# A change to a kernel

A Trainium2 kernel in raw Bass. Each change is traced through the code before it is run; then its result is given, and at the end why.

## The inputs

From the reference program:

~~~python
kernel_name = 'mk_seq_preln_d1_jaxref_r4_a006e2'
~~~

The reference program's inputs, by name, type and shape:

~~~text
L0_attn_x: float32 [2, 2048, 256]
L0_attn_wq: float32 [256, 256]
L0_attn_bq: float32 [256]
L0_attn_wk: float32 [256, 256]
L0_attn_bk: float32 [256]
L0_attn_wv: float32 [256, 256]
L0_attn_bv: float32 [256]
L0_attn_wo: float32 [256, 256]
L0_attn_bo: float32 [256]
L0_attn_w3d: float32 [3, 256]
L0_attn_b3d: float32 [3]
L0_ffn_gate_w: float32 [8, 256]
L0_ffn_gate_bias: float32 [8]
L0_ffn_w1: float32 [8, 256, 256]
L0_ffn_w3: float32 [8, 256, 256]
L0_ffn_w2: float32 [8, 256, 256]
L0_ffn_sw1: float32 [512, 256]
L0_ffn_sw3: float32 [512, 256]
L0_ffn_sw2: float32 [256, 512]
~~~

## The kernel

This version passes the check below. Parts that the changes do not touch are left out, as marked.

~~~python
import concourse.bass as bass
from concourse import mybir
from contextlib import ExitStack
P = 128
NB, S, D = 2, 2048, 256
NT = NB * S // P
TB = S // P
GT = 4
GB = TB // GT
KC = D // P
NX, TOPK = 8, 2
XW = D + NX
PW = 4 + NX
MW = XW + PW
VW = 2 * XW + 2
TRI = sum(S - P * k for k in range(TB))
KR = 32
NR = P
ONE_Q, ONE_K = 27, 29
NQ = 4
N_H, N_LH, N_LL, N_FQ, N_POS = 2, 4, 7, 14, 15
N_ACT, N_DVE = 10, 2
N_P = TB - GT + 2
N_LO = 4
NE = 8
NG = NT // GT
NS = 512
# ... lines 28 to 33 stand in the diff
MEAN, RSTD, FIRST, HOME, W1, DW = range(D, RW)
NYS = 4
H = 16
SCALE = 1.0 / (D // H) ** 0.5
EPS = 1e-5
f32 = mybir.dt.float32
f32r = mybir.dt.float32r
bf16 = mybir.dt.bfloat16
i32 = mybir.dt.int32
u32 = mybir.dt.uint32
ALU = mybir.AluOpType
ACT = mybir.ActivationFunctionType
AX = mybir.AxisListType
def wide_tile(T, i):
    return flat(T[:, bass.ds(i, 1), 0:XW])
def flat(ap):
    return ap.rearrange("p a n -> p (a n)")
def tile_of(T, i):
    return flat(T[:, bass.ds(i, 1), 0:D])
def attention_and_experts(nc, x, wv, bv, woT, bo, w3dT, b3d, gateT, gate_bias, wT, sw13T, sw2T, out):
    x_v = x.rearrange("b (t p) d -> p (b t) d", p=P)
    out_v = out.rearrange("b (t p) d -> p (b t) d", p=P)
    xs = nc.dram_tensor("slots_in", (NSLOT * P, RW), f32, kind="Internal").ap()
    ys = nc.dram_tensor("token_out", ((TOPK * NT + NSLOT) * P, D), f32, kind="Internal").ap()
    xs_p = xs.rearrange("(i p) d -> p i d", p=P)
    ys_p = ys.rearrange("(n p) d -> p n d", p=P)
    outer = ExitStack()
    X = outer.enter_context(nc.sbuf_tensor("X", [P, NT, XW], f32))
    st1 = outer.enter_context(nc.sbuf_tensor("st1", [P, NT, 6], f32))
    mv1 = outer.enter_context(nc.sbuf_tensor("mv1", [P, NT, 2], f32))
    ident = outer.enter_context(nc.sbuf_tensor("ident", [P, P], f32))
    eps_col = outer.enter_context(nc.sbuf_tensor("eps_col", [P, 1], f32))
    std1 = outer.enter_context(nc.sbuf_tensor("std1", [P, NT], f32))
    rstd1 = outer.enter_context(nc.sbuf_tensor("rstd1", [P, NT], f32))
    table = outer.enter_context(nc.sbuf_tensor("table", [P, 1], f32))
    before = outer.enter_context(nc.sbuf_tensor("before", [P, P], bf16))
# ... lines 70 to 73 left out
    tile_id = outer.enter_context(nc.sbuf_tensor("tile_id", [P, NSLOT], f32))
# ... lines 75 to 88 left out
    sw2_hi = outer.enter_context(nc.sbuf_tensor("sw2_hi", [P, MC, D], f32r))
    sw2_raw, sw2_lo = whole_and_low("sw2", [P, MC, D])
# ... lines 91 to 94 left out
    with ExitStack() as first:
        def of_choice(name, shape, dt=f32):
            return first.enter_context(nc.sbuf_tensor(name, shape, dt))
        of_choice("ahead_of_choice", [P, N_AT])
        logit = of_choice("logit", [P, NT, NX])
        score = of_choice("score", [P, NT, NX])
        pick = [of_choice(f"pick{k}", [P, NT, NX]) for k in range(TOPK)]
# ... lines 102 to 106 left out
    with ExitStack() as ctx:
        def sb(name, shape, dt=f32):
            return ctx.enter_context(nc.sbuf_tensor(name, shape, dt))
        def sem(name):
            return ctx.enter_context(nc.semaphore(name))
# ... lines 112 to 121 left out
        shift = sb("shift", [P, XW])
        w3_sq = sb("w3_sq", [P, KC, 3])
        reach = sb("reach", [P, 3])
# ... lines 125 to 127 left out
        no_row = sb("no_row", [P, NSLOT])
        one_zero = sb("one_zero", [P, TB, 2])
        st = sb("st", [P, TB, 6])
        mv = sb("mv", [P, TB, 2])
        std = sb("std", [P, TB])
        rstd = sb("rstd", [P, TB])
        VO = sb("VO", [P, TB, VW], f32r)
        pos = sb("pos", [P, TB, 3])
        pmax = sb("pmax", [P, 1])
        pbits = sb("pbits", [P, 1], i32)
        magic = sb("magic", [P, 1])
        hsum = sb("hsum", [P, TB, 3])
        l = sb("l", [P, TB, 3])
        terms = sb("terms", [P, TB, 9])
        t3 = sb("t3", [P, TB, 3])
        t3b = sb("t3b", [P, TB, 3])
        nrm = sb("nrm", [P, TB, 2])
        nrm2 = sb("nrm2", [P, TB, 2, 2])
        rden = sb("rden", [P, GT])
        with ExitStack() as first:
            def early(name, shape):
                return first.enter_context(nc.sbuf_tensor(name, shape, f32))
            wv_raw = early("wv_raw", [P, KC, D])
            woT_raw = early("woT_raw", [P, KC, D])
            FQ = early("FQ", [P, TB, P // KR, KR])
            FK = early("FK", [P, TB, P // KR, KR])
            wo_raw = early("wo_raw", [P, KC, D])
            bv_all = early("bv_all", [P, 2, KC, P])
            WoG = early("WoG", [P, KC, NX])
        E_hi = sb("E_hi", [P, NE, 512], f32r)
        E_lo = sb("E_lo", [P, NE, 512], f32r)
# ... lines 159 to 165 stand in the diff
        O_ps = (bank[4:8], bank[0:4])
        Q_ps = bank[0:4]
        N_ps = bank[4:8]
        s_x = [sem(f"s_x_group{g}") for g in range(GB)]
        s_zero = sem("s_zero")
        s_wv = sem("s_wv")
        s_wo = sem("s_wo")
        s_w3 = sem("s_w3")
        s_bcol = sem("s_bcol")
        s_b3 = sem("s_b3")
        s_bo = sem("s_bo")
        s_wst = sem("s_wst")
        s_wmv = sem("s_wmv")
        s_wot = sem("s_wot")
        s_wor = sem("s_wor")
        s_wog = sem("s_wog")
        s_wogr = sem("s_wogr")
        s_xg = sem("s_xg")
        s_st1 = sem("s_st1")
        s_mv1 = sem("s_mv1")
        s_xn0 = sem("s_xn0")
        s_t0 = sem("s_t0")
        s_h0 = sem("s_h0")
        s_lgc = sem("s_lgc")
        s_w = [sem(f"s_w{k}") for k in range(2)]
        s_shi = sem("s_shi")
        s_gate = sem("s_gate")
        s_std0 = sem("s_std0")
        s_rstd0 = sem("s_rstd0")
        s_re = sem("s_re")
        s_ex0 = sem("s_ex0")
# ... lines 197 to 202 left out
        s_cps = sem("s_cps")
# ... lines 204 to 214 left out
        s_xtl = sem("s_xtl")
# ... lines 216 to 222 left out
        s_c = sem("s_c")
        s_w3q = sem("s_w3q")
        s_rps = sem("s_rps")
        s_reach = sem("s_reach")
# ... lines 227 to 244 left out
        def shared_piece(w):
# ... lines 246 to 248 left out
            tiles = slice((w - n) * MC // 2, (w - n + 1) * MC // 2)
# ... lines 250 to 281 left out
        def _(sp):
# ... lines 283 to 291 left out
            for i in range(0, NSLOT, 9):
                w = min(9, NSLOT - i)
# ... lines 294 to 303 left out
        def _(pool):
# ... lines 305 to 312 left out
            pool.iota(no_row[:, :], pattern=[[P, NSLOT]], base=TOPK * NT * P, channel_multiplier=1,
# ... lines 314 to 318 left out
            for b in range(NB):
# ... lines 320 to 334 left out
                def add_shift(tiles):
                    for t in tiles:
                        pool.tensor_tensor(tile_of(X, b * TB + t), tile_of(X, b * TB + t), shift[:, 0:D], ALU.add)\
# ... lines 338 to 352 left out
                if b == 0:
                    pool.wait_ge(s_c, 1)
                    pool.wait_ge(s_bo, 16)
                    pool.tensor_tensor(shift[:, 0:D], shift[:, 0:D], bo_all[:, :], ALU.add).then_inc(s_shift, 1)
# ... lines 357 to 374 left out
                logits = X[:, b * TB:(b + 1) * TB, D:XW]
                pool.tensor_tensor(logits, logits, shift[:, D:XW].unsqueeze(1).to_broadcast([P, TB, NX]), ALU.add)\
# ... lines 377 to 383 left out
                if b == 0:
# ... lines 385 to 391 left out
                    pool.iota(tile_id[:, :], pattern=[[P, NSLOT]], base=0, channel_multiplier=0,
# ... lines 393 to 397 left out
        def _(act):
# ... lines 399 to 406 left out
            act.dma_start(bo_all[:, :], bo.rearrange("(a n) -> a n", a=1).to_broadcast([P, D])).then_inc(s_bo, 16)
            act.wait_ge(s_const, 11)
            act.activation(table[:, :], eps_col[:, :], ACT.Sqrt)
            for b in range(NB):
                def deviation(g0, n):
                    tiles = slice(g0 * GT, (g0 + n) * GT)
                    act.wait_ge(s_mv, TB * b + (g0 + n) * GT)
                    act.activation(std[:, tiles], mv[:, tiles, 1], ACT.Sqrt, bias=eps_col[:, 0:1]).then_inc(s_std, n)
                def group_hi(g):
                    for c in range(KC):
                        act.wait_ge(s_T, KC * (b * GB + g) + c + 1)
                        act.activation(XT_hi[:, g % 2, c, :], T_ps[g % 2][c][:, :], ACT.Copy).then_inc(s_xth, 1)
                def value_hi(g, j):
                    t = g * GT + j
                    act.wait_ge(s_vps[j % 2], 2 * (b * GB + g) + j // 2 + 1)
                    if g < GB - 1:
                        act.activation(X[:, b * TB + t, D:XW], V_ps[j][:, XW + 4:MW], ACT.Copy)
                    act.activation(VO[:, t, 0:XW], V_ps[j][:, 0:XW], ACT.Copy, scale=rstd[:, t:t + 1])\
                       .then_inc(s_voh, 1)
                group_hi(0)
                if b == 0:
                    deviation(0, 1)
                    group_hi(1)
                    for c in range(KC):
                        act.wait_ge(s_Mps, c + 1)
                        act.activation(M_hi[:, c, 0:XW], M_ps[c][:, 0:XW], ACT.Copy).then_inc(s_chi, 1)
                else:
                    deviation(0, GB)
                for g in range(GB):
                    if g + 1 < GB:
                        if b > 0 or g > 0:
# ... lines 438 to 452 stand in the diff
                                   ACT.Copy, scale=-2.0).then_inc(s_fka, 1)
                act.wait_ge(s_fz, 4 * (b + 1))
                act.wait_ge(s_f, N_POS * b + N_H)
                act.activation(FK[:, :, 0, 0:3], terms[:, :, 0:3], ACT.Copy, scale=-2.0).then_inc(s_fka, 1)
                act.activation(FQ[:, :, 0, 0:3], terms[:, :, 0:3], ACT.Copy).then_inc(s_fka, 1)
                key_terms(3, 2, 0)
                value_hi(GB - 1, 0)
                act.wait_ge(s_pos, N_P * b + N_P - 1)
                act.activation(X[:, b * TB + TB - GT:b * TB + TB, D:XW], P_ps[:, :, 4:PW], ACT.Copy).then_inc(s_xg, 1)
                act.wait_ge(s_f, N_POS * b + N_LH)
                key_terms(9, 3, 3)
                value_hi(GB - 1, 1)
                act.wait_ge(s_f, N_POS * b + N_LL)
                key_terms(18, 3, 6)
                value_hi(GB - 1, 2)
                value_hi(GB - 1, 3)
                act.wait_ge(s_part, 2)
                def turn_out(n):
                    kind, g = TURNS[n]
                    act.wait_ge(s_ft, len(TURNS) * b + n + 1)
                    if kind == "Q":
                        act.activation(QT[0:NR, columns(g)], F_ps[n % 4][0:NR, :], ACT.Copy).then_inc(s_fr, 1)
                    else:
                        act.activation(KTh[0:NR, columns(g)], F_ps[n % 4][0:NR, :], ACT.Copy,
                                       scale=part[0:NR, 0:1]).then_inc(s_fr, 1)
                        act.activation(KTl[0:NR, columns(g)], F_ps[n % 4][0:NR, :], ACT.Copy,
                                       scale=part[0:NR, 1:2]).then_inc(s_fr, 1)
                for n in range(N_FIRST):
                    if n not in BY_DVE:
                        turn_out(n)
                def high_part(n):
# ... lines 484 to 486 left out
                    act.activation(E_hi[:, n % NE, 0:w], blk, ACT.Copy).then_inc(s_eh_act, 1)
                def shared_hi(w):
                    raw, hi, _ = shared_piece(w)
                    act.wait_ge(s_w[w // (2 * KC)], 16)
                    act.activation(hi, raw, ACT.Copy).then_inc(s_shi, 1)
                rows = n = 0
                for half in halves:
                    for kt in range(GT * half[-1] + GT):
# ... lines 495 to 499 left out
                        act.activation(row, row, ACT.Sqrt).then_inc(s_dist, 1)
                    rows += GT * half[-1] + GT
                    if b + 1 == NB and rows == NROW:
                        act.wait_ge(s_mv1, TB)
                        act.activation(std1[:, 0:TB], mv1[:, 0:TB, 1], ACT.Sqrt, bias=eps_col[:, 0:1])\
                           .then_inc(s_std0, 1)
                    act.wait_ge(s_dist, b * NROW + rows)
                    for Q in half:
                        for kt in range(GT * Q + GT):
                            blk = block_of(Q, kt)[0]
                            act.activation(blk, blk, ACT.Exp, scale=-SCALE).then_inc(s_exp, 1)
# ... lines 511 to 522 left out
            act.activation(table[:, :], eps_col[:, :], ACT.Sqrt)
            for G in range(2):
                for c in range(KC):
                    act.wait_ge(s_t0, KC * G + c + 1)
                    act.activation(XT2_hi[:, G, c, :], N_ps[KC * G + c][:, :], ACT.Copy).then_inc(s_h0, 1)
        @block.vector
        def _(dve):
            dve.sem_inc(s_xtl, 2 * KC)
# ... lines 531 to 556 left out
            def group_lo(b, g):
                for c in range(KC):
                    dve.wait_ge(s_xth, KC * (b * GB + g) + c + 1)
                    dve.tensor_tensor(XT_lo[:, g % 2, c, :], T_ps[g % 2][c][:, :],
                                      XT_hi[:, g % 2, c, :].bitcast(f32), ALU.subtract).then_inc(s_xtl, 1)
            dve.wait_ge(s_const, 11)
            dve.tensor_copy(VO[:, :, XW:XW + 2], one_zero[:, :, :]).then_inc(s_M, 1)
# ... lines 564 to 581 left out
            dve.tensor_copy(M_hi[:, :, XW:MW], w3_raw[:, :, :]).then_inc(s_w3c, 1)
            dve.tensor_tensor(w3_sq[:, :, :], w3_raw[:, :, 0:3], w3_raw[:, :, 0:3], ALU.mult).then_inc(s_w3q, 1)
            dve.wait_ge(s_w3c, 2)
            dve.tensor_tensor(M_lo[:, :, XW:MW], w3_raw[:, :, :], M_hi[:, :, XW:MW].bitcast(f32), ALU.subtract)\
# ... lines 586 to 589 left out
            for c in range(KC):
                dve.wait_ge(s_chi, c + 1)
                dve.tensor_tensor(M_lo[:, c, 0:XW], M_ps[c][:, 0:XW], M_hi[:, c, 0:XW].bitcast(f32), ALU.subtract)\
                   .then_inc(s_M, 1)
            over_std(0, 0, 1)
            def scale_of_positions():
                dve.wait_ge(s_reach, 1)
                dve.wait_ge(s_b3, 16)
                dve.tensor_reduce(most[:, 0:1], reach[:, :], AX.X, ALU.max).then_inc(s_magic, 1)
# ... lines 599 to 601 left out
                dve.tensor_tensor(pmax[:, :], most[:, 0:1], most[:, 1:2], ALU.add).then_inc(s_magic, 1)
# ... lines 603 to 608 left out
            for b in range(NB):
                def value_lo(g, j):
                    t = g * GT + j
                    dve.wait_ge(s_voh, b * TB + t + 1)
                    dve.scalar_tensor_tensor(out=VO[:, t, XW + 2:VW], in0=V_ps[j][:, 0:XW], scalar=rstd[:, t:t + 1],
                                             in1=VO[:, t, 0:XW].bitcast(f32), op0=ALU.mult,
                                             op1=ALU.subtract).then_inc(s_vol, 1)
                for g in range(GB):
# ... lines 617 to 625 left out
                    for j in range(GT):
# ... lines 627 to 630 left out
                        dve.scalar_tensor_tensor(out=pos[:, t, :], in0=V_ps[j][:, XW:XW + 3], scalar=rstd[:, t:t + 1],
                                                 in1=b3_all[:, :], op0=ALU.mult, op1=ALU.add).then_inc(s_pos, 1)
# ... lines 633 to 646 left out
                dve.tensor_tensor(last, last, b3_all[:, :].unsqueeze(1).to_broadcast([P, GT, 3]), ALU.add)\
# ... lines 648 to 651 left out
                put(dve.tensor_scalar(hsum[:, :, :], pos[:, :, :], magic[:, 0:1], None, ALU.add))
# ... lines 653 to 662 left out
                put(dve.scalar_tensor_tensor(out=t3b[:, :, :], in0=h, scalar=2.0, in1=l[:, :, :],
                                             op0=ALU.mult, op1=ALU.add))
# ... lines 665 to 668 left out
                put(dve.tensor_reduce(nrm[:, :, 0], t3[:, :, :], AX.X, ALU.add))
# ... lines 670 to 672 left out
                put(dve.tensor_reduce(nrm[:, :, 1], t3b[:, :, :], AX.X, ALU.add))
# ... lines 674 to 708 left out
                def finish(Q, j):
# ... lines 710 to 715 left out
                    dve.reciprocal(rden[:, j:j + 1], O_ps[Q % 2][j][:, XW:XW + 1]).then_inc(s_rd, 1)
# ... lines 717 to 720 left out
                    dve.scalar_tensor_tensor(out=wide_tile(X, t), in0=O_ps[Q % 2][j][:, 0:XW], scalar=rden[:, j:j + 1],
                                             in1=wide_tile(X, t), op0=ALU.mult, op1=ALU.add).then_inc(s_x1, 1)
# ... lines 723 to 734 left out
                PK = [pick[k][:, 0:TB, :] for k in range(TOPK)]
# ... lines 736 to 741 left out
                def choice_of_batch0(n):
                    if n == 16:
# ... lines 744 to 747 left out
                        done(dve.tensor_tensor(L, X[:, 0:TB, D:XW], over_e(rstd1), ALU.mult))
# ... lines 749 to 751 left out
                    if n == 21:
# ... lines 753 to 755 left out
                        done(dve.tensor_reduce(red[:, 0:TB], TM, AX.X, ALU.add))
                        done(dve.reciprocal(red2[:, 0:TB], red[:, 0:TB]))
                    if n == 22:
                        done(dve.tensor_tensor(SC, TM, over_e(red2), ALU.mult))
                        done(dve.tensor_tensor(BI, SC, over_t(gbias), ALU.add))
# ... lines 761 to 764 left out
                    if n == 28:
                        done(dve.tensor_tensor(PK[0], over_t(rank), over_e(red2), ALU.is_equal))
                        done(dve.tensor_scalar(X[:, 0:TB, FIRST], red2[:, 0:TB], -1.0, float(NX), ALU.mult, ALU.add))
                        done(dve.scalar_tensor_tensor(out=BI, in0=PK[0], scalar=-3.0e38, in1=BI,
                                                      op0=ALU.mult, op1=ALU.add))
# ... lines 770 to 773 left out
                    if n == 31:
                        done(dve.tensor_tensor(PK[1], over_t(rank), over_e(red2), ALU.is_equal))
                        done(dve.tensor_tensor(CH, PK[0], PK[1], ALU.add))
                    if n == 32:
                        done(dve.tensor_tensor(TM, PK[1], SC, ALU.mult))
                        done(dve.tensor_reduce(X[:, 0:TB, W1], TM, AX.X, ALU.add))
                    if n == 33:
                        done(dve.tensor_tensor(TM, PK[0], SC, ALU.mult))
                        done(dve.tensor_reduce(X[:, 0:TB, DW], TM, AX.X, ALU.add))
# ... lines 783 to 828 left out
        def _(pe):
            pe.sem_inc(s_eb, NE)
            pe.wait_ge(s_const, 11)
            def group_transpose(b, g):
                G = b * GB + g
                pe.wait_ge(s_x[g], 16 * b + 16)
                for c in range(KC):
                    pe.wait_ge(s_xtl, KC * G + c + 1)
# ... lines 837 to 840 left out
            def positions(b):
                g = GB - 1
                G = b * GB + g
                pe.wait_ge(s_xtl, KC * G + 3 * KC)
                for j in range(GT):
                    tok = slice(j * P, (j + 1) * P)
                    for c in range(KC):
                        hi, lo = XT_hi[:, g % 2, c, tok], XT_lo[:, g % 2, c, tok]
                        pe.matmul(P_ps[:, j, :], hi, M_hi[:, c, XW:MW], start=(c == 0), stop=False)
                        pe.matmul(P_ps[:, j, :], hi, M_lo[:, c, XW:MW], start=False, stop=False)
                        mm = pe.matmul(P_ps[:, j, :], lo, M_hi[:, c, XW:MW], start=False, stop=(c == KC - 1))
                mm.then_inc(s_pps, 1)
            def values(b, g, tiles):
                G = b * GB + g
                pe.wait_ge(s_xtl, KC * G + 3 * KC)
                for j in tiles:
                    pe.wait_ge(s_vol, GT * G + j + 1)
                    tok = slice(j * P, (j + 1) * P)
                    w = MW if g < GB - 1 else XW
# ... lines 860 to 880 left out
            for c in range(KC):
                mm = pe.matmul(w3_ps, mean_of[:, :], w3_raw[:, c, :], start=(c == 0), stop=(c == KC - 1))
            mm.then_inc(s_w3m, 1)
            group_transpose(0, 1)
            value_weights(1)
            pe.wait_ge(s_wor, 1)
            pe.wait_ge(s_w3c, 1)
            for cd in range(KC):
                for cn in range(KC):
                    mm = pe.matmul(wog_ps[:, cd * NX:(cd + 1) * NX], wo_raw[:, cn, cd * P:(cd + 1) * P],
                                   w3_raw[:, cn, 4:PW], start=(cn == 0), stop=(cn == KC - 1))
            mm.then_inc(s_wog, 1)
            pe.wait_ge(s_wogr, 1)
            for ci in range(KC):
                for cd in range(KC):
                    mm = pe.matmul(M_ps[ci][:, D:XW], wv_raw[:, cd, ci * P:(ci + 1) * P], WoG[:, cd, :],
                                   start=(cd == 0), stop=(cd == KC - 1))
                mm.then_inc(s_Mps, 1)
            def constants():
                pe.wait_ge(s_bv, 2)
                for cd in range(KC):
                    pe.matmul(c_ps, bv_all[:, 0, cd, :], woT_raw[:, cd, :], start=(cd == 0), stop=(cd == KC - 1))
                for cd in range(KC):
                    pe.matmul(g_ps, bv_all[:, 0, cd, :], WoG[:, cd, :], start=(cd == 0), stop=False)
                for cn in range(KC):
                    mm = pe.matmul(g_ps, bv_all[:, 1, cn, :], w3_raw[:, cn, 4:PW], start=False, stop=(cn == KC - 1))
                mm.then_inc(s_cps, 1)
                pe.wait_ge(s_w3q, 1)
                for c in range(KC):
                    mm = pe.matmul(reach_ps, mean_of[:, :], w3_sq[:, c, :], start=(c == 0), stop=(c == KC - 1))
                mm.then_inc(s_rps, 1)
# ... lines 912 to 929 stand in the diff
                            pe.wait_ge(s_x1, b * TB + GT + j + 1)
                            values(b, 0, [j])
                    else:
                        if g + 1 < GB:
                            group_transpose(b, g + 1)
                        else:
                            positions(b)
                        values(b, g, range(GT))
                def copied(n):
                    pe.wait_ge(s_fr, N_ACT * b + copied_by_act(n))
                    pe.wait_ge(s_frd, N_DVE * b + copied_by_dve(n))
                def turn(n):
                    kind, g = TURNS[n]
                    pe.wait_ge(s_f, N_POS * b + (N_FQ if kind == "Q" else N_POS))
                    pe.wait_ge(s_fka, 5 * b + 5)
                    if n >= 4:
                        copied(n - 3)
                    F = FQ if kind == "Q" else FK
                    for j in range(GT):
                        mm = pe.transpose(F_ps[n % 4][0:NR, j * P:(j + 1) * P],
                                          F[:, g * GT + j, :, :].rearrange("p a n -> p (a n)"), ident[:, :])
                    mm.then_inc(s_ft, 1)
                for n in range(N_FIRST):
                    turn(n)
                first = len(halves[0])
                need = {(0, 0): 2, (1, 0): 3, (1, GT): 4, (2, 0): 6, (2, 2 * GT): 7, (3, 3 * GT): 8}
                for n, (Q, kt) in enumerate(sq_blocks):
                    if n < NQ:
                        pe.wait_ge(s_vol, GT + TB * b + TB - GT + n + 1)
                    if (Q, kt) in need:
                        copied(need[Q, kt])
# ... lines 961 to 968 left out
                for n, (Q, kt) in enumerate(blocks):
# ... lines 970 to 985 left out
                    for qt in range(q0, GT * Q + GT):
                        j = qt - GT * Q
                        if kt == 0:
                            pe.wait_ge(s_x1, b * TB + GT * Q + j + 1)
                        cols = slice((qt - q0) * P, (qt - q0 + 1) * P)
                        pe.matmul(O_ps[Q % 2][j][:, 0:XW + 2], E_hi[:, n % NE, cols], VO[:, kt, 0:XW + 2],
                                  start=(kt == 0), stop=False)
                        pe.matmul(O_ps[Q % 2][j][:, 0:XW], E_hi[:, n % NE, cols], VO[:, kt, XW + 2:VW],
                                  start=False, stop=False)
                        mm = pe.matmul(O_ps[Q % 2][j][:, 0:XW + 2], E_lo[:, n % NE, cols], VO[:, kt, 0:XW + 2],
                                       start=False, stop=(kt == qt))
                        if kt == qt and j < GT - 1:
                            mm.then_inc(s_acc, 1)
                    mm.then_inc(s_eb, 1)
    with ExitStack() as ctx:
        def sb(name, shape, dt=f32):
            return ctx.enter_context(nc.sbuf_tensor(name, shape, dt))
        def sem(name):
            return ctx.enter_context(nc.semaphore(name))
        mv, std, rstd = mv1, std1, rstd1
        XT_hi, XT_lo = XT2_hi, XT2_lo
        with ExitStack() as first:
            first.enter_context(nc.sbuf_tensor("rows_turned", [P, 3, 2 * KC * GT * P], f32))
            sg = first.enter_context(nc.sbuf_tensor("sg", [P, 2, GT * P], f32))
            h_hi = first.enter_context(nc.sbuf_tensor("h_hi", [P, 2, GT * P], f32r))
            with nc.sbuf_tensor("hf", [P, 2, GT * P], f32) as hf:
                pass
            h_lo = first.enter_context(nc.sbuf_tensor("h_lo", [P, 2, GT * P], f32r))
        XS = sb("XS", [P, 4, RW])
        XSN = sb("XSN", [P, 2, D])
        sr = sb("sr", [P, 2, D])
        hr = sb("hr", [P, 2, D])
        hT_hi = sb("hT_hi", [P, 2, KC, P], f32r)
# ... lines 1019 to 1027 stand in the diff
        upto = sb("upto", [P, NX, NT])
        passed = sb("passed", [P, NSLOT, NX])
        is_first = sb("is_first", [P, NSLOT])
        back = sb("back", [P, NSLOT])
        home = sb("home", [P, NSLOT])
        to_row = sb("to_row", [P, NSLOT], u32)
        by_weight = sb("by_weight", [P, NSLOT])
        slot = [sb(f"slot{k}", [P, NT], u32) for k in range(TOPK)]
        n_i = sb("n_i", [P, NX], i32)
        n_j = sb("n_j", [P, NX], i32)
        n_f = sb("n_f", [P, NX])
        ends = sb("ends", [P, NX])
        base = sb("base", [P, NX])
        which = sb("which", [P, NSLOT])
        expert = sb("expert", [P, NSLOT], i32)
        with nc.sbuf_tensor("W_hi", [P, KC, NX, 3 * D], f32r) as W_hi:
            with nc.sbuf_tensor("W_raw", [P, KC, NX, 3 * D], f32) as W_raw:
                pass
            with nc.sbuf_tensor("W_lo", [P, KC, NX, 3 * D], f32r) as W_lo:
                pass
        YG = sb("YG", [P, NT, TOPK, D])
        sb("W_rest", [P, 2 * KC * NX * 3 * D - NT * TOPK * D])
        bank = [ctx.enter_context(nc.psum_tensor(f"bank{i}", [P, 512], f32)) for i in range(8)]
        C_ps = (bank[1][:, 0:NT * NX], bank[1][:, NT * NX:2 * NT * NX])
        T_ps, G_ps, U_ps, Z_ps = bank[0:2], bank[2:4], bank[4:6], bank[6:8]
        XT_ps, S_ps, HT_ps, Y_ps = bank[0:2], bank[2:4], bank[4:6], bank[6:8]
        s_home = sem("f_home")
        s_std = sem("f_std")
        s_rstd = sem("f_rstd")
        s_xn = sem("f_xn")
        s_T = sem("f_T")
        s_xth = sem("f_xth")
        s_xtl = sem("f_xtl")
        s_g = sem("f_g")
        s_u = sem("f_u")
        s_sg = sem("f_sg")
        s_hf = sem("f_hf")
        s_hh = sem("f_hh")
        s_hl = sem("f_hl")
# ... lines 1067 to 1072 stand in the diff
        s_slot = sem("f_slot")
        s_sc = [sem(f"f_sc{g}") for g in range(NG)]
        s_cols = sem("f_cols")
        s_sel = sem("f_sel")
        s_sn = sem("f_sn")
        s_wr = sem("f_wr")
        s_wrh = sem("f_wrh")
        s_wrl = sem("f_wrl")
        s_xs = [sem(f"f_xs{i}") for i in range(4)]
        s_xsT = sem("f_xsT")
        s_xsh = sem("f_xsh")
        s_xsl = sem("f_xsl")
        s_s1 = sem("f_s1")
        s_sr = sem("f_sr")
        s_hr = sem("f_hr")
        s_hT = sem("f_hT")
        s_hTh = sem("f_hTh")
        s_hTl = sem("f_hTl")
        s_s2 = sem("f_s2")
        s_ys = sem("f_ys")
        s_yst = [sem(f"f_yst{i}") for i in range(NYS)]
        s_yg = [sem(f"f_yg{g}") for g in range(NG)]
        s_meta = sem("f_meta")
        s_mt = sem("f_mt")
        s_y = sem("f_y")
        s_yy = sem("f_yy")
        s_out = sem("f_out")
        N_XTL = KC
        N_TURNED = 2
        N_EARLY = 4
        HALF = 6
        def place(G):
            return G % 2 if G < HALF else (G - HALF) % 2
        def group_to_add(n):
            return {2: [0], 3: [1], 4: [2], 5: [3, 4], 6: [5], 7: [6]}.get(n - MC * HALF, [])
        def pairs_to_add(n):
            return {1: [0], 2: [1], 3: [2], 4: [3, 4], 5: [5], 6: [6], 7: [7]}.get(n - MC * HALF, [])
        def rows_back(v):
            return 16 * len(range(v, NSLOT, NYS))
        block = ctx.enter_context(nc.Block())
        @block.sync
        def _(sp):
# ... lines 1115 to 1118 left out
            for g in range(NG):
                sp.wait_ge(s_sc[g], 16 * TOPK * GT)
            for k in range(4):
                sp.dma_start(XS[:, k, :], xs_p[:, k, :]).then_inc(s_xs[k], 16)
            for i in range(4, NSLOT):
# ... lines 1124 to 1128 left out
            for g in range(NG):
                for k in range(TOPK):
# ... lines 1131 to 1138 left out
        def _(pool):
# ... lines 1140 to 1144 left out
            def scatter(t, k):
                pool.indirect_dma_start(out=xs,
                                        out_offset=bass.IndirectOffsetOnAxis(ap=slot[k][:, t:t + 1], axis=0),
                                        in_=X[:, t, 0:RW], in_offset=None).then_inc(s_sc[t // GT], 16)
# ... lines 1149 to 1155 left out
            for t in range(GT, NT):
                if t % GT == 0 and t >= 2 * GT:
                    pool.wait_ge(s_sc[t // GT - 2], 16 * TOPK * GT)
                for k in range(TOPK):
                    scatter(t, k)
            def meta_of(i):
# ... lines 1162 to 1164 left out
                pool.tensor_tensor(home[:, i:i + 1], back[:, i:i + 1], row[:, HOME:HOME + 1], ALU.add).then_inc(s_meta, 1)
                pool.tensor_tensor(by_weight[:, i:i + 1], is_first[:, i:i + 1], row[:, DW:DW + 1], ALU.mult)\
                    .then_inc(s_meta, 1)
                pool.wait_ge(s_meta, 2 * i + 2)
                pool.tensor_copy(to_row[:, i:i + 1], home[:, i:i + 1]).then_inc(s_mt, 1)
                pool.tensor_tensor(by_weight[:, i:i + 1], by_weight[:, i:i + 1], row[:, W1:W1 + 1], ALU.add)\
# ... lines 1171 to 1174 left out
            for i in range(NSLOT):
                if i + 3 < NSLOT:
# ... lines 1177 to 1182 left out
        def _(act):
            act.sem_inc(s_ys, 2)
            act.sem_inc(s_xth, N_TURNED * KC)
            act.activation(std[:, TB:NT], mv[:, TB:NT, 1], ACT.Sqrt, bias=eps_col[:, 0:1]).then_inc(s_std, 1)
            act.activation(table[:, :], eps_col[:, :], ACT.Exp)
            def group_hi(G):
                for c in range(KC):
                    act.wait_ge(s_T, KC * G + c + 1)
                    act.activation(XT_hi[:, place(G), c, :], T_ps[c][:, :], ACT.Copy).then_inc(s_xth, 1)
# ... lines 1192 to 1196 left out
            def chunk_hi(n):
# ... lines 1198 to 1200 left out
                act.activation(h_hi[:, n % 2, :], hf[:, n % 2, :], ACT.Copy).then_inc(s_hh, 1)
            def shared(groups):
                for G in groups:
                    for n in range(MC * G, MC * G + MC):
                        gate_silu(n)
                        chunk_hi(n)
                        if n % MC == 2 and G + 1 in groups and G + 1 >= N_TURNED:
                            group_hi(G + 1)
                        w = n - MC
                        if w == 0:
                            act.wait_ge(s_wr, 16 * NX)
                        if 0 <= w < KC * NX:
                            act.activation(W_hi[:, w % KC, w // KC, :], W_raw[:, w % KC, w // KC, :],
                                           ACT.Copy).then_inc(s_wrh, 1)
# ... lines 1215 to 1217 left out
            def hidden_hi(i, v):
                act.wait_ge(s_hT, i + 1)
                act.activation(hT_hi[:, v, :, :], HT_ps[v][:, 0:D].rearrange("p (c n) -> p c n", c=KC), ACT.Copy)\
# ... lines 1221 to 1224 left out
            def tokens_hi(i, v):
                act.wait_ge(s_xsT, i + 1)
                act.activation(XST_hi[:, v, :, :], XT_ps[v][:, 0:D].rearrange("p (c n) -> p c n", c=KC), ACT.Copy)\
                   .then_inc(s_xsh, 1)
            def output(i, v):
# ... lines 1230 to 1233 left out
                act.activation(YS[:, i % NYS, :], Y_ps[v][:, 0:D], ACT.Copy, scale=by_weight[:, i:i + 1])\
                   .then_inc(s_ys, 1)
            for i in range(-3, NSLOT):
                if i + 3 < NSLOT:
                    tokens_hi(i + 3, (i + 3) % 2)
                if 0 <= i + 2 < NSLOT:
                    silu(i + 2, i % 2)
                if 0 <= i + 1 < NSLOT:
# ... lines 1242 to 1249 left out
        def _(dve):
            dve.sem_inc(s_xtl, N_XTL + N_TURNED * KC)
# ... lines 1252 to 1261 left out
            def group_lo(G):
                for c in range(KC):
                    dve.wait_ge(s_xth, KC * G + c + 1)
                    dve.tensor_tensor(XT_lo[:, place(G), c, :], T_ps[c][:, :], XT_hi[:, place(G), c, :].bitcast(f32),
                                      ALU.subtract).then_inc(s_xtl, 1)
# ... lines 1267 to 1286 left out
            PK = [pick[k][:, TB:NT, :] for k in range(TOPK)]
# ... lines 1288 to 1291 left out
            done(dve.tensor_tensor(L, X[:, TB:NT, D:XW], over_e(rstd), ALU.mult))
# ... lines 1293 to 1295 left out
            done(dve.tensor_reduce(r1, TM, AX.X, ALU.add))
            done(dve.reciprocal(r2, r1))
            done(dve.tensor_tensor(SC, TM, over_e(red2), ALU.mult))
            done(dve.tensor_tensor(BI, SC, over_t(gbias), ALU.add))
            for k in range(TOPK):
# ... lines 1301 to 1309 left out
                if k + 1 < TOPK:
                    hidden_low(0)
                    dve.tensor_scalar(X[:, TB:NT, FIRST], r2, -1.0, float(NX), ALU.mult, ALU.add).then_inc(s_cols, 1)
                    dve.wait_ge(s_cols, 1)
                    done(dve.scalar_tensor_tensor(out=BI, in0=PK[k], scalar=-3.0e38, in1=BI,
                                                  op0=ALU.mult, op1=ALU.add))
                    hidden_whole(1)
            done(dve.tensor_tensor(CH, PK[0], PK[1], ALU.add))
            assert step[0] == N_CHOSEN
            for k, out in ((1, X[:, TB:NT, W1]), (0, X[:, TB:NT, DW])):
                done(dve.tensor_tensor(TM, PK[k], SC, ALU.mult))
                done(dve.tensor_reduce(out, TM, AX.X, ALU.add))
            done(dve.tensor_tensor(X[:, TB:NT, DW], X[:, TB:NT, DW], X[:, TB:NT, W1], ALU.subtract))
            hidden_whole(2)
            dve.wait_ge(s_cnt, 1)
            done(dve.tensor_copy(total[:, :, :], C_ps[1].rearrange("p (t e) -> p e t", t=NT)))
            flat3 = [ap[:, :, :].rearrange("p e t -> p (e t)") for ap in (keep, total, upto)]
            done(dve.tensor_tensor_scan(out=flat3[2], data0=flat3[0], data1=flat3[1], initial=0.0,
                                        op0=ALU.mult, op1=ALU.add))
            done(dve.tensor_scalar(n_i[:, :], upto[:, :, NT - 1], float(P - 1), None, ALU.add))
            done(dve.tensor_scalar(n_j[:, :], n_i[:, :], 0x7FFFFFFF - (P - 1), None, ALU.bitwise_and))
            done(dve.tensor_copy(n_f[:, :], n_j[:, :]))
            hidden_low(2)
            done(dve.tensor_tensor_scan(out=ends[:, :], data0=one8[:, :], data1=n_f[:, :], initial=0.0,
                                        op0=ALU.mult, op1=ALU.add))
            done(dve.tensor_tensor(base[:, :], ends[:, :], n_f[:, :], ALU.subtract))
            done(dve.tensor_tensor(upto[:, :, :], upto[:, :, :],
                                   base[:, :].unsqueeze(2).to_broadcast([P, NX, NT]), ALU.add))
            done(dve.tensor_tensor(slot_e[:, :, :], C_ps[0].rearrange("p (t e) -> p t e", t=NT),
                                   upto[:, :, :].rearrange("p e t -> p t e"), ALU.add))
            for k in range(TOPK):
                done(dve.tensor_tensor(tmp[:, :, :], pick[k][:, :, :], slot_e[:, :, :], ALU.mult))
                done(dve.tensor_reduce(red[:, :], tmp[:, :, :], AX.X, ALU.add))
                dve.tensor_copy(slot[k][:, :], red[:, :]).then_inc(s_slot, 1)
                if k == 0:
                    hidden_whole(3)
            hidden_low(3)
            def slot_experts():
                done(dve.tensor_tensor(passed[:, :, :], tile_id[:, :].unsqueeze(2).to_broadcast([P, NSLOT, NX]),
                                       ends[:, :].unsqueeze(1).to_broadcast([P, NSLOT, NX]), ALU.is_ge))
                done(dve.tensor_reduce(which[:, :], passed[:, :, :], AX.X, ALU.add))
                done(dve.tensor_scalar(expert[:, :], which[:, :], float(NX - 1), None, ALU.min))
# ... lines 1352 to 1357 stand in the diff
                    dve.tensor_tensor(X[:, tiles, 0:D], X[:, tiles, 0:D], YG[:, tiles, 0, :], ALU.add)\
                       .then_inc(s_y, 2)
            def add_pairs(g):
                dve.wait_ge(s_yg[g], 16 * TOPK)
                for h in range(0, GT, 2):
                    tiles = slice(g * GT + h, g * GT + h + 2)
                    dve.tensor_tensor(YG[:, tiles, 0, :], YG[:, tiles, 0, :], YG[:, tiles, 1, :], ALU.add)\
                       .then_inc(s_yy, 1)
            def add_shared(G, z):
                if z == 0:
# ... lines 1368 to 1381 stand in the diff
                            for g in group_to_add(n):
                                add_routed(g)
                            for g in pairs_to_add(n):
                                add_pairs(g)
                        if n >= N_EARLY:
                            hidden_low(n)
                        w = n - MC
                        if 0 <= w < KC * NX:
                            dve.wait_ge(s_wrh, w + 1)
                            dve.tensor_tensor(W_lo[:, w % KC, w // KC, :], W_raw[:, w % KC, w // KC, :],
                                              W_hi[:, w % KC, w // KC, :].bitcast(f32), ALU.subtract)\
                               .then_inc(s_wrl, 1)
                        if n % MC == 0 and G - 1 in groups:
                            add_shared(G - 1, 0)
                            add_shared(G - 1, 1)
                        if n % MC == 1 and G + 1 in groups and G + 1 >= N_TURNED:
                            group_xn(G + 1)
                        if n % MC == 2 and G + 1 in groups and G + 1 >= N_TURNED:
                            group_lo(G + 1)
                add_shared(groups[-1], 0)
                add_shared(groups[-1], 1)
            shared(range(HALF))
            def hidden_lo(i, v):
                dve.wait_ge(s_hTh, i + 1)
                dve.tensor_tensor(hT_lo[:, v, :, :], HT_ps[v][:, 0:D].rearrange("p (c n) -> p c n", c=KC),
                                  hT_hi[:, v, :, :].bitcast(f32), ALU.subtract).then_inc(s_hTl, 1)
            def hidden(i, v):
                dve.wait_ge(s_sr, i + 1)
                dve.tensor_tensor(hr[:, v, :], S_ps[v][:, D:2 * D], sr[:, v, :], ALU.mult).then_inc(s_hr, 1)
            def slot_rows(i):
                dve.wait_ge(s_xs[i % 4], 16 * (i // 4) + 16)
# ... lines 1413 to 1417 left out
                dve.tensor_scalar(is_first[:, i:i + 1], row[:, FIRST:FIRST + 1], which[:, i:i + 1], None,
                                  ALU.is_equal).then_inc(s_sel, 1)
                dve.tensor_scalar(back[:, i:i + 1], row[:, FIRST:FIRST + 1], which[:, i:i + 1], -float(P * NT),
# ... lines 1421 to 1426 left out
            for i in range(-3, NSLOT):
                if i + 4 < NSLOT:
                    slot_rows(i + 4)
                if i + 3 < NSLOT:
                    tokens_lo(i + 3, (i + 3) % 2)
                if 0 <= i + 2 < NSLOT:
                    hidden(i + 2, i % 2)
                if 0 <= i + 1 < NSLOT:
                    hidden_lo(i + 1, (i + 1) % 2)
            dve.wait_ge(s_xsT, NSLOT)
            dve.wait_ge(s_mt, 2 * NSLOT)
# ... lines 1438 to 1444 left out
        def _(pe):
# ... lines 1446 to 1449 left out
            def group_transpose(G):
                pe.wait_ge(s_xn, GT * G + GT)
                for c in range(KC):
                    pe.wait_ge(s_xtl, N_XTL + KC * (G - 1) + c + 1)
# ... lines 1454 to 1457 left out
            def products(n):
                G, m = n // MC, n % MC
                pe.wait_ge(s_xtl, N_XTL + KC * G + KC)
# ... lines 1461 to 1468 left out
            def outputs(n):
                G, m = n // MC, n % MC
                pe.wait_ge(s_hl, n + 1)
                for j in range(GT):
                    if m == 0 and j % 2 == 0 and G > 0:
                        pe.wait_ge(s_zf, 2 * (G - 1) + j // 2 + 1)
                    tok = slice(j * P, (j + 1) * P)
                    mm = three(Z_ps[j // 2][:, (j % 2) * D:(j % 2 + 1) * D], h_hi[:, n % 2, tok],
                               h_lo[:, n % 2, tok], sw2_hi[:, m, :], sw2_lo[:, m, :],
                               m == 0 and j % 2 == 0, m == MC - 1, skip_group_check=True)
                    if m == MC - 1 and j == 1:
                        mm.then_inc(s_z, 1)
                mm.then_inc(s_hu, 1)
            def shared(groups, ahead):
                for G in groups:
                    for n in range(MC * G, MC * G + MC):
# ... lines 1485 to 1488 left out
                        if n > MC * groups[0]:
                            outputs(n - 1)
                        if n % MC == 2 and G + 1 in groups and G + 1 >= N_TURNED:
# ... lines 1492 to 1494 left out
                outputs(MC * groups[-1] + MC - 1)
# ... lines 1496 to 1506 left out
            pe.wait_ge(s_zf, 2 * HALF)
# ... lines 1508 to 1541 left out
            for i in range(-3, NSLOT):
                v = i % 2
                if i + 3 < NSLOT:
                    load_expert(i + 3, (i + 3) % 4)
                    transpose_tokens(i + 3, 1 - v, (i + 3) % 4, (i + 3) // 4)
                if 0 <= i + 2 < NSLOT:
                    gate_up(i + 2, v, (i + 2) % 4)
                if 0 <= i + 1 < NSLOT:
# ... lines 1550 to 1553 left out
            pe.wait_ge(s_ys, NSLOT + 2)
            shared(range(HALF, NG), ())
    outer.close()
def kernel(**inputs):
# ... lines 1558 to 1572 left out
    for name, v in laid.items():
        arrays[f"in_{name}_dram"] = v = _np.ascontiguousarray(v)
        args.append(nc.dram_tensor(f"in_{name}_dram", v.shape, _mybir.dt.from_np(v.dtype), kind="ExternalInput").ap())
    args.append(nc.dram_tensor("out_0_dram", (NB, S, D), f32, kind="ExternalOutput").ap())
# ... lines 1577 to 1579 left out
~~~

## The check

Each version is built for the chip and then run in the instruction-level simulator with its race detector on. The run must end, and the outputs must be finite and agree with the reference within bounds. A version can fail by a data race, a semaphore race, a deadlock, NaN or inf, wrong values, a read of memory that it has not written, or a refusal by the build. The simulator fills memory that was never written with NaN and refuses most reads of bytes that still belong to an earlier tile.

## Change 1, to the kernel above

~~~diff
--- before.py
+++ after.py
@@ -28,6 +28,7 @@
 MC = NS // P
 NSLOT = NT * TOPK + NX - 1
 N_CHOSEN = 19
+N_ASIDE = 2
 N_AT = TRI + KC * PW + P + KC * 8
 N_CHOICE = 6 * NT * NX + NT * NX // 2 + 2 * NT
 RW = D + 6
@@ -159,7 +160,7 @@
         bank = [ctx.enter_context(nc.psum_tensor(f"a_bank{i}", [P, 512], f32)) for i in range(8)]
         T_ps, V_ps = (bank[4:6], bank[6:8]), bank[0:4]
         M_ps = bank[0:2]
-        c_ps, g_ps, reach_ps = bank[4][:, 0:D], bank[4][:, D:XW], bank[4][:, XW:XW + 3]
+        c_ps, g_ps, reach_ps = bank[6][:, 0:D], bank[6][:, D:XW], bank[6][:, XW:XW + 3]
         wo_ps, w3_ps, wog_ps = bank[2], bank[3][:, 0:PW], bank[3][:, 16:16 + KC * NX]
         P_ps = bank[4][:, 0:GT * PW].rearrange("p (t c) -> p t c", t=GT)
         F_ps = bank[4:8]
@@ -438,15 +439,15 @@
                             group_hi(g + 1)
                         if b == 0:
                             deviation(g + 1, 1)
+                    if b == 0 and g == 1:
+                        act.wait_ge(s_cps, 1)
+                        act.wait_ge(s_rps, 1)
+                        act.activation(shift[:, :], bank[6][:, 0:XW], ACT.Copy).then_inc(s_c, 1)
+                        act.activation(reach[:, :], reach_ps, ACT.Sqrt, scale=float(D * D)).then_inc(s_reach, 1)
                     act.wait_ge(s_rstd, b * GB + g + 1)
                     if g < GB - 1:
                         for j in range(GT):
                             value_hi(g, j)
-                    if b == 0 and g == 0:
-                        act.wait_ge(s_cps, 1)
-                        act.wait_ge(s_rps, 1)
-                        act.activation(shift[:, :], bank[4][:, 0:XW], ACT.Copy).then_inc(s_c, 1)
-                        act.activation(reach[:, :], reach_ps, ACT.Sqrt, scale=float(D * D)).then_inc(s_reach, 1)
                 def key_terms(at, n, src):
                     act.activation(FK[:, :, 1, at:at + 3 * n].rearrange("p t (a c) -> p t a c", a=n),
                                    terms[:, :, src:src + 3].unsqueeze(2).to_broadcast([P, TB, n, 3]),
@@ -912,18 +913,19 @@
             for b in range(NB):
                 for g in range(GB):
                     if b == 0:
-                        if g == 1:
+                        if g == 2:
                             pe.wait_ge(s_c, 1)
                             pe.wait_ge(s_reach, 1)
                         if 1 < g + 1 < GB:
                             group_transpose(0, g + 1)
+                        if g == 1:
+                            pe.wait_ge(s_xtl, 4 * KC)
+                            constants()
                         if g == 0:
                             pe.wait_ge(s_M, 4)
                         if g == GB - 1:
                             positions(0)
                         values(0, g, range(GT))
-                        if g == 0:
-                            constants()
                     elif g == 0:
                         group_transpose(b, 1)
                         for j in range(GT):
@@ -1019,9 +1021,9 @@
         hT_lo = sb("hT_lo", [P, 2, KC, P], f32r)
         XST_hi = sb("XST_hi", [P, 2, KC, P], f32r)
         XST_lo = sb("XST_lo", [P, 2, KC, P], f32r)
-        sb("rest", [P, 3 * 512 - 4 * 6])
         YS = sb("YS", [P, NYS, D])
-        sb("rest2", [P, N_AT - 16384])
+        ZT = sb("ZT", [P, N_ASIDE, GT, D])
+        sb("rest", [P, N_AT - 14872 - N_ASIDE * GT * D])
         sb("choice", [P, N_CHOICE])
         slot_e = sb("slot_e", [P, NT, NX])
         total = sb("total", [P, NX, NT])
@@ -1067,6 +1069,7 @@
         s_hu = sem("f_hu")
         s_z = sem("f_z")
         s_zf = sem("f_zf")
+        s_za = sem("f_za")
         s_r = sem("f_r")
         s_ex = sem("f_ex")
         s_cnt = sem("f_cnt")
@@ -1352,6 +1355,8 @@
                 dve.sem_inc(s_slot, 1)
             def add_routed(g):
                 dve.wait_ge(s_zf, 2 * g + 2)
+                if g < N_ASIDE:
+                    dve.wait_ge(s_za, 2 * g + 2)
                 for h in range(0, GT, 2):
                     tiles = slice(g * GT + h, g * GT + h + 2)
                     dve.wait_ge(s_yy, g * 2 + h // 2 + 1)
@@ -1368,14 +1373,26 @@
                     dve.wait_ge(s_z, G + 1)
                 else:
                     dve.wait_ge(s_hu, MC * G + MC)
+                if G < N_ASIDE:
+                    dve.tensor_copy(ZT[:, G, 2 * z:2 * z + 2, :], Z_ps[z][:, :].rearrange("p (t n) -> p t n", t=2))\
+                       .then_inc(s_zf, 1)
+                    return
                 dve.wait_ge(s_sc[G], 16 * TOPK * GT)
                 xz = X[:, G * GT + 2 * z:G * GT + 2 * z + 2, 0:D]
                 dve.tensor_tensor(xz, xz, Z_ps[z][:, :].rearrange("p (t n) -> p t n", t=2), ALU.add).then_inc(s_zf, 1)
+            def add_aside(G):
+                dve.wait_ge(s_zf, 2 * G + 2)
+                dve.wait_ge(s_sc[G], 16 * TOPK * GT)
+                for z in range(2):
+                    xz = X[:, G * GT + 2 * z:G * GT + 2 * z + 2, 0:D]
+                    dve.tensor_tensor(xz, xz, ZT[:, G, 2 * z:2 * z + 2, :], ALU.add).then_inc(s_za, 1)
             def shared(groups):
                 for G in groups:
                     for n in range(MC * G, MC * G + MC):
                         if n >= N_EARLY:
                             hidden_whole(n)
+                        if MC * 5 <= n < MC * 5 + N_ASIDE:
+                            add_aside(n - MC * 5)
                         if n == MC:
                             slot_experts()
                         if G >= HALF:
~~~

### Trace

1. The hunks in order.
   - Constants: `N_ASIDE = 2` is new.
   - Banks: `c_ps, g_ps, reach_ps` go from bank[4] to bank[6], same columns.
   - ACT: the instructions that fill `shift` and `reach` move from the end of g=0 to g=1, after `group_hi(2)` and `deviation(2, 1)` and before the `s_rstd` wait.
   - PE: `constants()` moves from the end of g=0 to g=1, behind `s_xtl` >= 8. The `s_c`/`s_reach` waits move from g=1 to g=2.
   - SBUF: the filler `rest` before `YS` goes, `ZT` [P,2,4,256] is new, and one filler is resized.
   - Semaphores: `s_za` is new.
   - DVE: `add_routed` gains a `s_za` wait, `add_shared` copies Z to ZT for G<2, and `add_aside` is new and is called at n=20 and 21.

2. Who last used bank 6 before `constants()`? `T_ps = (bank[4:6], bank[6:8])`, so group 1 with c=0 is transposed there. ACT reads it in `group_hi(1)` and DVE reads it in `group_lo(0, 1)`. `dve.sem_inc(s_xtl, 2 * KC)` gives 4, group 0 brings 6, and group 1 brings 8. `pe.wait_ge(s_xtl, 4 * KC)` is 8, so both DVE reads have completed. Each DVE read itself waited on `s_xth` for the ACT read of the same bank, so ACT is covered too.

3. Who writes bank 6 next? In g=1 the call is `group_transpose(0, 2)`, into banks 4 and 5. `values(0, 1)` uses `V_ps`, banks 0 to 3. In g=2 `group_transpose(0, 3)` writes banks 6 and 7, and `s_c` >= 1 and `s_reach` >= 1 stand directly before it. Both increments sit on the ACT instructions that read bank 6. The move of the waits to g=2 matches the move of the bank.

4. Does bank 4 still need a wait at g=1? The constants are no longer there. Its earlier content is group 0, whose DVE read of c=0 is `s_xtl` >= 5, exactly what `group_transpose(0, 2)` asks (KC*2+0+1). `positions(0)` at g=3 asks for `s_xtl` >= 12, after group 2 has been read. Bank 4 is covered.

5. Accumulation bits: c_ps finishes its group before g_ps starts with `start=(cd == 0)`, and reach_ps starts after g_ps stops. The Trainium skill's PSUM page says a first matmul clears bits over the bank but leaves the data. None of the completed sums is added to again, so the shared bank gives correct values.

6. Can ACT and PE wait on each other? ACT at g=0 does `deviation(1, 1)` and `value_hi(0, 0..3)`. At g=1 it does `group_hi(2)`, which needs PE's group 2 transpose; PE issues that before `constants()`. `constants()` needs `s_xtl` 8, hence `group_lo(0, 1)`, hence `group_hi(1)`, which ACT ran before its g loop. Then `s_cps` and `s_rps` arrive and ACT goes on to `value_hi(1, j)`. PE's `values(0, 1)` comes after `constants()`, and no input of `constants()` depends on it. No cycle is seen between these two engines.

7. Do DVE or Pool close a cycle? `scale_of_positions` waits for `s_reach`, and the line calling it is left out. `magic` is first needed in the printed code after the g loop, at `put(dve.tensor_scalar(hsum...`. ACT now also needs `s_mv` >= 12 before it produces reach. If the call stood before the group 2 statistics there would be a stall; the printed lines do not show that. Pool waits for `s_c` before adding `bo_all`, and its only printed dependants are later shifts of X. This stays a residual risk.

8. Are the operands of `constants()` still alive? `woT_raw`, `bv_all` and `WoG` lie under `E_hi`/`E_lo`. `high_part` and `split_lo` write those only after the turns, which come after PE's whole g loop. The delay by one group is harmless.

9. Space in the second phase, in floats. N_AT is 17408+24+128+16 = 17576. Before: 1512 + 1024 + (N_AT-16384) = N_AT-13848. After: 1024 + 2048 + (N_AT-14872-2048) = N_AT-13848. `choice` and everything after it keep their addresses, and the new filler is 656, positive.

10. What lies under `ZT`? XS to XST_lo take 1048+7*512 = 4632, YS ends at 5656, and ZT spans 5656 to 7704 from the start of XS. Does that touch `sg` and `h_hi`, live during the shared groups? The `first` stack holds 6144+3*1024 = 9216 floats, and both filler formulas count it before XS: 16384 = 9216+7168 and 14872 = 9216+5656. By that accounting ZT is at 14872 to 16920, clear of `h_lo`'s end at 9216 and of `choice` at 17576. Yet the printed `with ExitStack() as first` closes before `XS`. If its space were reused, ZT would cover `sg` and part of `h_hi`. `choice` can line up with `ahead_of_choice` only under the 9216 accounting, though the allocator's placement cannot be fully derived from the printed parts. The doubt stays as a possible race, not an established one.

11. ZT's data path. G=0: after `s_z` or `s_hu`, `tensor_copy` reads Z_ps[0] and Z_ps[1] into ZT[:,0,0:2] and [2:4], bringing `s_zf` to 2. G=1 brings it to 4. PE reopens Z banks on `s_zf`, still raised by the instruction that reads the bank. An fp32 PSUM read with an SBUF write is legal on VectorE.

12. `add_aside(0)` runs at n=20 and waits for `s_zf` >= 2 and `s_sc[0]` >= 16*2*4 = 128, so the ZT writes and the scatter's reads of X are complete. It raises `s_za` to 2; at n=21 `add_aside(1)` brings 4. Both lie in G=5, inside `shared(range(6))`, and never recur in groups 6 and 7. All halves of ZT read were written under that name.

13. `add_routed(0)` asks for `s_za` >= 2 and `add_routed(1)` for 4; both run at n-24 = 2 and 3, long afterwards. G=2 to 7 keep the direct add. The removed early `s_sc[0]`/`s_sc[1]` waits protected only X of those groups, and the X write moved along with the waits. `group_xn` touches groups 2 and up. `s_za` has one incrementing engine and ordered thresholds.

14. Weighing: the bank move closes by `s_xtl` >= 8 and by the g=2 waits. The riskiest new access is the DVE write of ZT, whose values are ordered by `s_zf` and whose place rests on the 9216 accounting. The unseen call of `scale_of_positions` is second. No printed line establishes a fault, so the forecast is a pass with some doubt over placement.

Verdict before the run: it passes the check (chance of passing: 71 in 100).

### Result

The version read memory that it had not written, or went out of bounds.

~~~text
RuntimeError: Attempt to read data for sbuf tensor sg (id: 90) accessed memory that's potentially conflicting with
  - ZT (line 1004, 
~~~

## Trying a fix

The message, cut after the name, says that a read of `sg` meets bytes of `ZT`. Step 10 left this open and weighed it wrongly. The block with `rows_turned` closes before `XS`, so `XS` starts where `rows_turned` did. Counted from there, `sg` spans 6144 to 7168, `h_hi` to 8192 and `h_lo` to 9216. `ZT` spans 5656 to 7704, over `sg` and half of `h_hi`, while the shared groups run. Dropping `rest` and putting `ZT` after `YS` brought this about. This repair uses 2048 floats from 9216 on without growth. `choice`, `slot_e`, `total`, `upto` and `passed` end at 11424, and their printed uses end before `add_shared(0, 0)`, so their space serves.

~~~diff
--- before.py
+++ after.py
@@ -1022,12 +1022,18 @@
         XST_hi = sb("XST_hi", [P, 2, KC, P], f32r)
         XST_lo = sb("XST_lo", [P, 2, KC, P], f32r)
+        sb("rest", [P, 3 * 512 - 4 * 6])
         YS = sb("YS", [P, NYS, D])
+        sb("rest2", [P, N_AT - 16384])
+        with ExitStack() as first:
+            def until_aside(name, shape):
+                return first.enter_context(nc.sbuf_tensor(name, shape, f32))
+            until_aside("choice", [P, N_CHOICE])
+            slot_e = until_aside("slot_e", [P, NT, NX])
+            total = until_aside("total", [P, NX, NT])
+            upto = until_aside("upto", [P, NX, NT])
+            passed = until_aside("passed", [P, NSLOT, NX])
+        sb("ahead_of_aside", [P, 9216 - 7168 - (N_AT - 16384)])
         ZT = sb("ZT", [P, N_ASIDE, GT, D])
-        sb("rest", [P, N_AT - 14872 - N_ASIDE * GT * D])
-        sb("choice", [P, N_CHOICE])
-        slot_e = sb("slot_e", [P, NT, NX])
-        total = sb("total", [P, NX, NT])
-        upto = sb("upto", [P, NX, NT])
-        passed = sb("passed", [P, NSLOT, NX])
+        sb("after_aside", [P, 7168 + (N_AT - 16384) + N_CHOICE + 3 * NX * NT + NSLOT * NX - 9216 - N_ASIDE * GT * D])
         is_first = sb("is_first", [P, NSLOT])
         back = sb("back", [P, NSLOT])
~~~

`ZT` now spans 9216 to 11264, past `h_lo`. The fillers of 856 and 160 floats keep `is_first` and all later tensors at their addresses before the change, so the total does not grow. At n=4 `slot_experts()` reads `passed` before `add_shared(0, 0)` writes `ZT`, both on DVE. The risks are a left-out late use of a shared name, a tensor of the first phase living there, and the unseen wait for `reach`. A pass is likelier than not. Chance of passing: 77 in 100.

The patched version passed the check.

The run confirms that the patched version passes; it was not run on a chip. The patch cures the overlap: `ZT` starts at 9216, where `h_lo` ends, and both groups stay set aside. It adds no wait and keeps the total at what it was before the change. It gives up separate space for `slot_e`, `total`, `upto` and `passed`, so `ZT` must be written after their last use. The run does not single out the restored start of `YS`, which no run tested alone.

## Why change 1 failed

The rule is that a tensor may take the space of a closed stack only if no value there that is still to be read is overwritten; it comes from the code's scoping and the check. Before the change, `sb("rest", [P, 3 * 512 - 4 * 6])` put `YS` over `sg`, and no Z copy went there. A chip would likely be harmed too (not run): `add_aside` reads `ZT` at n = 20 and 21, after many chunks have reused the `sg` buffer.

The trace in hindsight. Step 10 went wrong. It computed the right interval, "ZT spans 5656 to 7704 from the start of XS", and even wrote that with reuse "ZT would cover `sg` and part of `h_hi`". It then preferred a reading in which `XS` follows the 9216 floats, because 16384 = 9216 + 7168 seemed to fit. That equality names no tensor, while the printed scoping decides. The old filler shows it as well, since 4632 + 1512 = 6144 is exactly the start of `sg`.

Step 12 repeated the miss by checking only that `ZT` was written under its name, not who writes those bytes between the copy and `add_aside`. Step 14 let the 9216 accounting carry the pass. Step 9's sums are right, but show only that `choice` and what follows stay put. Step 7's doubt about `scale_of_positions` concerns lines that the patched version leaves alone, and that version passes.

To carry over. When a tensor or a filler among hand-placed SBUF tensors is added, removed, moved or resized, lay out both scopes in floats from the address where the closed stack began, and compare each new tensor's lifetime with every tensor still in use at those bytes.
